# A change to a kernel

A Trainium2 kernel in Tile for eight cores. Each change is traced through the code before it is run; then its result is given, and at the end why.

## The inputs

From the reference program:

~~~python
kernel_name = 'mk_seq_preln_d1_jaxref_r4_4c3b13'
_drawn_inputs = setup_float32
def setup_float32(seed: int=0):
    np.random.seed(seed)
    _w = jnp.asarray
    def _L0_attn_setup():
        import jax, jax.numpy as jnp
        import numpy as np
        B, L, D = (8, 1024, 256)
        EPS = 1e-05
        key = jax.random.key(0)
        ks = jax.random.split(key, 8)
        s = 0.02
        return {'x': jax.random.normal(ks[0], (B, L, D), dtype=jnp.float32), 'decay': jnp.full((D,), 0.9, dtype=jnp.float32), 'Wr': jax.random.normal(ks[1], (D, D), dtype=jnp.float32) * s, 'br': jnp.zeros((D,), dtype=jnp.float32), 'Wg': jax.random.normal(ks[2], (D, D), dtype=jnp.float32) * s, 'bg': jnp.zeros((D,), dtype=jnp.float32), 'Wo': jax.random.normal(ks[3], (D, D), dtype=jnp.float32) * s, 'bo': jnp.zeros((D,), dtype=jnp.float32), 'ln_w': jnp.ones((D,), dtype=jnp.float32), 'ln_b': jnp.zeros((D,), dtype=jnp.float32)}
    _L0_attn_in = _L0_attn_setup()
    def _L0_ffn_setup():
        import jax, jax.numpy as jnp
        import numpy as np
        NUM_HEADS = 16
        TOP_K = 2
        key = jax.random.key(0)
        ks = jax.random.split(key, 5)
        B, S, D, E = (4, 512, 256, 8)
        scale = 0.02
        return {'x': jax.random.normal(ks[0], (B, S, D), dtype=jnp.float32), 'W_qkv': jax.random.normal(ks[1], (D, 3 * D), dtype=jnp.float32) * scale, 'b_qkv': jnp.zeros((3 * D,), dtype=jnp.float32), 'W_gate': jax.random.normal(ks[2], (D, E), dtype=jnp.float32) * scale, 'b_gate': jnp.zeros((E,), dtype=jnp.float32), 'W_experts': jax.random.normal(ks[3], (E, D, D), dtype=jnp.float32) * scale, 'b_experts': jnp.zeros((E, D), dtype=jnp.float32)}
    _L0_ffn_in = _L0_ffn_setup()
    _d = {'L0_attn_x': _L0_attn_in['x'], 'L0_attn_decay': _L0_attn_in['decay'], 'L0_attn_Wr': _L0_attn_in['Wr'], 'L0_attn_br': _L0_attn_in['br'], 'L0_attn_Wg': _L0_attn_in['Wg'], 'L0_attn_bg': _L0_attn_in['bg'], 'L0_attn_Wo': _L0_attn_in['Wo'], 'L0_attn_bo': _L0_attn_in['bo'], 'L0_attn_ln_w': _L0_attn_in['ln_w'], 'L0_attn_ln_b': _L0_attn_in['ln_b'], 'L0_ffn_W_qkv': _L0_ffn_in['W_qkv'], 'L0_ffn_b_qkv': _L0_ffn_in['b_qkv'], 'L0_ffn_W_gate': _L0_ffn_in['W_gate'], 'L0_ffn_b_gate': _L0_ffn_in['b_gate'], 'L0_ffn_W_experts': _L0_ffn_in['W_experts'], 'L0_ffn_b_experts': _L0_ffn_in['b_experts']}
    _x0 = _d['L0_attn_x']
    _d['L0_attn_x'] = jax.random.normal(jax.random.fold_in(jax.random.key(0), 1), (4, 2048, 256), dtype=_x0.dtype)
    del _x0
    return _d
def setup_float32(seed=0):
    import zlib
    import numpy as np
    out = dict(_drawn_inputs(seed))
    spreads = {'L0_attn_decay': (0.8999999761581421, 0.2),
     'L0_attn_br': (0.0, 0.1),
     'L0_attn_bg': (0.0, 0.447),
     'L0_attn_bo': (0.0, 0.1),
     'L0_attn_ln_w': (1.0, 0.2),
     'L0_attn_ln_b': (0.0, 0.1),
     'L0_ffn_b_qkv': (0.0, 0.1),
     'L0_ffn_b_gate': (0.0, 0.1),
     'L0_ffn_b_experts': (0.0, 0.349)}
    factors = {}
    for name, (base, spread) in spreads.items():
        noise = np.random.default_rng([zlib.crc32(name.encode()), seed]).standard_normal(out[name].shape)
        drawn = base * np.exp(spread * noise) if base else spread * noise
        out[name] = jnp.asarray(drawn.astype(out[name].dtype))
    for name, factor in factors.items():
        out[name] = (out[name] * factor).astype(out[name].dtype)
    return out
def setup_inputs():
    return {k: jnp.asarray(v).astype(jnp.bfloat16) for k, v in setup_float32(0).items()}
~~~

## The kernel

This version passes the check below. Parts that the changes do not touch are left out, as marked.

~~~python
from collections import deque
from contextlib import ExitStack
import numpy as np
from concourse import bass, mybir
BF = mybir.dt.bfloat16
F32 = mybir.dt.float32
ACT = mybir.ActivationFunctionType
OP = mybir.AluOpType
AX = mybir.AxisListType
ENG = mybir.EngineType
NC = 8
NB = 4
L = 2048
D = 256
TOK = L // NC
W = 64
T = TOK + W
H = 16
HD = 16
VW = 17
E = 8
EPS = 1e-5
NFLAG = 12
TIGHT = 2.0 ** -5
WIDE = 15.0
ITERS = 3
STEP = 3
SLOT = 1340
HOLD = -1
def input_shard_spec():
    return {}
def kernel(tc, ins, outs):
# ... lines 33 to 46 left out
    with ExitStack() as st:
        wp = st.enter_context(tc.sbuf_pool(name="work", bufs=2))
# ... lines 49 to 54 left out
        def big_psum(shape, dtype):
            n = 1
            for k in shape[1:]:
                n *= k
            t = scp.tile([128, 1536 if dtype == F32 else 3072], dtype, name="sc")
            a = t[:, 0:n]
            if len(shape) == 3:
                a = a.rearrange("p (a b) -> p a b", a=shape[1])
            return a
        def small_psum(shape, dtype):
            return mp.tile(shape, dtype, name="m")[:]
        identf = cp.tile([128, 128], F32, name="identf")
        ident = cp.tile([128, 128], BF, name="ident")
        g.memset(identf[:], 0.0)
        g.affine_select(out=identf[:], in_=identf[:], compare_op=OP.not_equal, fill=1.0, base=0, pattern=[[-1, 128]], channel_multiplier=1)
        nhalf = cp.tile([128, 3], F32, name="nhalf")
        v.memset(nhalf[:], -0.5)
        ones = cp.tile([1, 128], BF, name="ones")
        v.memset(ones[:], 1.0)
        v.tensor_copy(ident[:], identf[:])
        zeros = cp.tile([128, VW], BF, name="zeros")
        v.memset(zeros[:], 0.0)
        def load_x(b):
            xt = cp.tile([128, 2, D], BF, name="xt%d" % b)
            nc.sync.dma_start(out=xt[:], in_=x[b, bass.ds(pid * TOK, TOK), :].rearrange("(t p) d -> p t d", p=128))
            xw = cp.tile([W, D], BF, name="xw%d" % b)
            nc.sync.dma_start(out=xw[:], in_=x[b, bass.ds((pid * TOK + (L - W)) % L, W), :])
            return xt, xw
        def row(ap):
            return ap.rearrange("(o n) -> o n", o=1)
        wg = cp.tile([128, 2, D], BF, name="wg")
        wr = cp.tile([128, 2, D], BF, name="wr")
        wo = cp.tile([128, 2, D], BF, name="wo")
        def load_sq(t, n):
            nc.scalar.dma_start(out=t[:], in_=ins["L0_attn_" + n][:, :].rearrange("(c p) d -> p c d", p=128))
        cols = cp.tile([128, 5, 2], BF, name="cols")
        def load_col(e, i, n):
            e.dma_start(out=cols[:, i, :], in_=ins["L0_attn_" + n][:].rearrange("(c p) -> p c", p=128))
# ... lines 93 to 98 left out
        rmask = cp.tile([128, 1], F32, name="rmask")
# ... lines 100 to 102 left out
        eo = cp.tile([128, 2], F32, name="eo")
        nc.gpsimd.dma_start(out=eo[:], in_=eo_d[:, :])
        load_sq(wo, "Wo")
        wqkv = cp.tile([128, 2, 768], BF, name="wqkv")
        nc.sync.dma_start(out=wqkv[:], in_=ins["L0_ffn_W_qkv"][:, :].rearrange("(c p) n -> p c n", p=128))
        rows = cp.tile([1, 4, D], BF, name="rows")
# ... lines 109 to 111 left out
        wgate = cp.tile([128, 2, E], BF, name="wgate")
        nc.sync.dma_start(out=wgate[:], in_=ins["L0_ffn_W_gate"][:, :].rearrange("(c p) e -> p c e", p=128))
        bgate = cp.tile([1, E], BF, name="bgate")
        nc.sync.dma_start(out=bgate[:], in_=row(ins["L0_ffn_b_gate"][:]))
        bexp = cp.tile([E + 1, D], BF, name="bexp")
        nc.sync.dma_start(out=bexp[0:E, :], in_=ins["L0_ffn_b_experts"][:, :])
        nc.sync.dma_start(out=bexp[E:E + 1, :], in_=row(ins["L0_ffn_b_qkv"][2 * D:3 * D]))
        cTs = [cp.tile([E + 1, TOK], BF, name="cT%d" % i) for i in range(2)]
        wexp = cp.tile([128, 2, E, D], BF, name="wexp")
# ... lines 121 to 123 left out
        marks = cp.tile([128, NC, 2], F32, name="marks")
        g.memset(marks[:], 1.0)
        good = cp.tile([1, 1], mybir.dt.int32, name="good")
        avt = avp.tile([128, 2 * TOK], F32, name="avt")
        colf = cp.tile([128, 5, 2], F32, name="colf")
        br = colf[:, 2]
        bgh = cp.tile([128, 2], F32, name="bgh")
        th0 = cp.tile([128, 2], F32, name="th0")
        df = cp.tile([128, 2], F32, name="df")
        om2 = cp.tile([128, 2], F32, name="om2")
        om2m = cp.tile([128, 2], F32, name="om2m")
        dfb = cp.tile([128, 2, T], F32, name="dfb")
        qkbf = cp.tile([128, 4], F32, name="qkbf")
        qkbe = cp.tile([128, 2, 2], F32, name="qkbe")
        wgT = cp.tile([128, 2, D], BF, name="wgT")
        wrT = cp.tile([128, 2, D], BF, name="wrT")
        woT = cp.tile([128, 2, D], BF, name="woT")
        wot1 = cp.tile([128, 2, D], BF, name="wot1")
        woc = cp.tile([128, 2, D], BF, name="woc")
        crow = cp.tile([128, D], F32, name="crow")
        meanm = cp.tile([128, 128], BF, name="meanm")
        lnbb = cp.tile([128, 2, 128], BF, name="lnbb")
        wqk = cp.tile([128, 2, 4, 128], BF, name="wqk")
        bqk = cp.tile([1, 4, 128], BF, name="bqk")
        def transpose_weight(src, dst, scale=1.0):
            ps = big_psum([128, 2, D], BF)
            for c in range(2):
                for k in range(2):
                    pe.transpose(ps[:, c, k * 128:(k + 1) * 128], src[:, k, c * 128:(c + 1) * 128], ident[:])
            s.activation(dst[:], ps, ACT.Copy, scale=scale)
        def setup_decay():
            v.tensor_copy(colf[:, 0:3], cols[:, 0:3])
            s.activation(th0[:], colf[:, 0], ACT.Tanh, scale=0.5)
            v.tensor_scalar(bgh[:], colf[:, 1], 0.5, None, OP.mult)
            v.tensor_scalar(om2[:], th0[:], -0.25, 0.25, OP.mult, OP.add)
            v.tensor_scalar(om2m[:], om2[:], rmask[:], None, OP.mult)
            v.tensor_scalar(df[:], th0[:], 0.5, 0.5, OP.mult, OP.add)
            for c in range(2):
                g.tensor_copy(dfb[:, c, :], df[:, c:c + 1].to_broadcast([128, T]))
        def setup_wo():
            transpose_weight(wo, woT)
            g.tensor_copy(colf[:, 3:5], cols[:, 3:5])
            g.memset(meanm[:], 1.0 / D)
            for c in range(2):
                s.activation(wot1[:, c, :], woT[:, c, :], ACT.Copy, scale=colf[:, 3, c:c + 1])
                g.tensor_copy(lnbb[:, c, :], cols[:, 4, c:c + 1].to_broadcast([128, 128]))
            yield
            ps = small_psum([128, 2, D], F32)
            for c in range(2):
                pe.matmul(ps[:, 0, 0:D], lhsT=meanm[:], rhs=wot1[:, c, :], start=(c == 0), stop=(c == 1))
            for c in range(2):
                pe.matmul(ps[:, 1, 0:D], lhsT=lnbb[:, c, :], rhs=woT[:, c, :], start=(c == 0), stop=False)
            pe.matmul(ps[:, 1, 0:D], lhsT=ones[:], rhs=rows[:, 0, :], start=False, stop=True)
            s.activation(crow[:], ps[:, 1, 0:D], ACT.Copy)
            for c in range(2):
                v.tensor_tensor(woc[:, c, :], wot1[:, c, :], ps[:, 0, 0:D], OP.subtract)
                yield
        def setup_qk():
# ... lines 182 to 189 left out
            for a in range(4):
                pe.matmul(ps[:, a:a + 1], lhsT=bqk[:, a, :], rhs=ones[:, 0:1], start=True, stop=True)
            s.activation(qkbf[:], ps, ACT.Copy)
            for e in range(2):
                g.tensor_scalar(qkbe[:, e, :], qkbf[:, 0:2], eo[:, e:e + 1], None, OP.mult)
# ... lines 195 to 198 left out
        def spin(n):
            if "to" not in warm:
                warm["to"] = small_psum([128, 512], F32)
            for _ in range(n):
                pe.matmul(warm["to"], lhsT=ident[:], rhs=wg[:].rearrange("p a b -> p (a b)"), start=True, stop=True)
        def rsqrt(var, n):
            a = wp.tile([128, n], F32, name="rsa%d" % n)
            v.tensor_scalar(a[:], var, EPS, None, OP.add)
            r = wp.tile([128, n], F32, name="rsr%d" % n)
            g.tensor_tensor(r[:], a[:], nhalf[:, 0:n], OP.pow)
            return r
        def layer1(b, S):
            first = b == 0
            psum = big_psum if first else small_psum
            def pair(shape):
                if first:
                    return [psum(shape, F32) for _ in range(2)]
                t = psum([128, 2, shape[1]], F32)
                return [t[:, 0, :], t[:, 1, :], t]
            xt, xw = xs[b]
            stt = wp.tile([128, 3, 6], F32, name="st1")
            mv = wp.tile([128, 3, 2], F32, name="mv1")
            g.memset(mv[:], 1.0)
            for i in range(2):
                v.bn_stats(stt[:, i, :], xt[:, i, :])
            v.bn_stats(stt[0:W, 2, :], xw[:])
            for i in range(2):
                v.bn_aggr(mv[:, i, :], stt[:, i, :])
            v.bn_aggr(mv[0:W, 2, :], stt[0:W, 2, :])
            rstd = rsqrt(mv[:, :, 1], 3)
            yield 0, 1600, 900, 1
            xn = wp.tile([128, 3, D], BF, name="xn1")
            for i in (0, 1, 2):
                n = 128 if i < 2 else W
                src = xt[:, i, :] if i < 2 else xw[:]
                v.tensor_scalar(xn[0:n, i, :], src, mv[0:n, i, 0:1], rstd[0:n, i:i + 1], OP.subtract, OP.mult)
            yield 0, 500
            xT = wp.tile([128, 2, T], BF, name="xT1")
            ps = psum([128, 2, T], BF)
            for c in range(2):
                cs = slice(c * 128, (c + 1) * 128)
                for i in range(2):
                    pe.transpose(ps[:, c, W + i * 128:W + (i + 1) * 128], xn[:, i, cs], ident[:])
                pe.transpose(ps[:, c, 0:W], xn[0:W, 2, cs], ident[0:W, 0:W])
            for c in range(2):
                if first and c == 1:
                    s.activation(xT[:, c, :], ps[:, c, :], ACT.Copy)
                else:
                    v.tensor_copy(xT[:, c, :], ps[:, c, :])
            yield 300, 500
            a = wp.tile([128, 2, T], F32, name="a")
            th = wp.tile([128, 2, T], F32, name="th")
            u = wp.tile([128, 2, T], F32, name="u")
            hs = [wp.tile([128, 2, T + 1], BF, name="h%d" % i) for i in range(2)]
            for h in hs:
                g.memset(h[:, :, 0:1], 0.0)
            for c in range(2):
                cs = slice(c * 128, (c + 1) * 128)
                zp = psum([128, T], F32)
                for k in range(2):
                    pe.matmul(zp, lhsT=wgT[:, k, cs], rhs=xT[:, k, :], start=(k == 0), stop=(k == 1))
                if not first:
                    zs = wp.tile([128, T], F32, name="zs%d" % c)
                    v.tensor_copy(zs[:], zp)
                    zp = zs[:]
                    yield 270, 400, SLOT + 500, 1
                s.activation(th[:, c, :], zp, ACT.Tanh, bias=bgh[:, c:c + 1], scale=0.5)
                v.tensor_scalar(a[:, c, 0:W], th[:, c, 0:W], om2m[:, c:c + 1], om2m[:, c:c + 1], OP.mult, OP.add)
                if first:
                    s.activation(a[:, c, W:T], th[:, c, W:T], ACT.Identity, bias=om2[:, c:c + 1], scale=om2[:, c:c + 1])
                else:
                    v.tensor_scalar(a[:, c, W:T], th[:, c, W:T], om2[:, c:c + 1], om2[:, c:c + 1], OP.mult, OP.add)
                v.scalar_tensor_tensor(u[:, c, :], xT[:, c, :], br[:, c:c + 1], a[:, c, :], OP.subtract, OP.mult)
                yield 0, 900, 300, c
            for c in range(2):
                v.tensor_tensor_scan(hs[0][:, c, 1:T + 1], dfb[:, c, :], u[:, c, :], 0.0, OP.mult, OP.add)
            yield 0, 1450, 0
            cur = hs[0]
            for it in range(ITERS):
                new = hs[(it + 1) % 2]
                if it == ITERS - 1:
                    xc = wp.tile([128, 2, D], F32, name="xc")
                    g.tensor_tensor(xc[:], xt[:], crow[:, None, :].to_broadcast([128, 2, D]), OP.add)
                if first:
                    pts = [psum([128, T], F32) for _ in range(2)]
                    for k in range(2):
                        for c, pt in enumerate(pts):
                            if k == 0:
                                pe.matmul(pt, lhsT=ident[:], rhs=xT[:, c, :], start=True, stop=False)
                            pe.matmul(pt, lhsT=wrT[:, k, c * 128:(c + 1) * 128], rhs=cur[:, k, 0:T], start=False, stop=(k == 1))
                for c in range(2):
                    cs = slice(c * 128, (c + 1) * 128)
                    if first:
                        pt = pts[c]
                    else:
                        pt = psum([128, T], F32)
                        pe.matmul(pt, lhsT=ident[:], rhs=xT[:, c, :], start=True, stop=False)
                        for k in range(2):
                            pe.matmul(pt, lhsT=wrT[:, k, cs], rhs=cur[:, k, 0:T], start=False, stop=(k == 1))
                    v.scalar_tensor_tensor(u[:, c, :], pt, br[:, c:c + 1], a[:, c, :], OP.subtract, OP.mult)
                    if c == 0 and not first:
                        yield 400, 480
                for c in range(2):
                    v.tensor_tensor_scan(new[:, c, 1:T + 1], dfb[:, c, :], u[:, c, :], 0.0, OP.mult, OP.add)
                yield 400, 1950, 0, 0, 480
                cur = new
            if first:
                setup_qk()
            yp = psum([128, 2, D], BF)
            for i in range(2):
                for c in range(2):
                    pe.transpose(yp[:, i, c * 128:(c + 1) * 128], cur[:, c, W + 1 + i * 128:W + 1 + (i + 1) * 128], ident[:])
            sty = wp.tile([128, 2, 6], F32, name="sty")
            mvy = wp.tile([128, 2, 2], F32, name="mvy")
# ... lines 313 to 318 left out
            x1 = wp.tile([128, 2, D], F32, name="x1")
            st2 = wp.tile([128, 2, 6], F32, name="st2")
            mv2 = wp.tile([128, 2, 2], F32, name="mv2")
            ops = pair([128, D])
            for i, op in enumerate(ops[0:2]):
                for c in range(2):
                    pe.matmul(op, lhsT=cur[:, c, W + 1 + i * 128:W + 1 + (i + 1) * 128], rhs=woc[:, c, :], start=(c == 0), stop=(c == 1))
            for i, op in enumerate(ops[0:2]):
                v.scalar_tensor_tensor(x1[:, i, :], op, rstdy[:, i:i + 1], xc[:, i, :], OP.mult, OP.add)
            for i in range(2):
                v.bn_stats(st2[:, i, :], x1[:, i, :])
            for i in range(2):
                v.bn_aggr(mv2[:, i, :], st2[:, i, :])
            rstd2 = rsqrt(mv2[:, :, 1], 2)
            yield 520, 1800, 800, 1, 830
            xn2 = wp.tile([128, 2, D], BF, name="xn2")
            for i in range(2):
                v.tensor_scalar(xn2[:, i, :], x1[:, i, :], mv2[:, i, 0:1], rstd2[:, i:i + 1], OP.subtract, OP.mult)
            yield 0, 450
            tp = psum([128, 2, TOK], BF)
            for c in range(2):
                for i in range(2):
                    pe.transpose(tp[:, c, i * 128:(i + 1) * 128], xn2[:, i, c * 128:(c + 1) * 128], ident[:])
            xT2 = wp.tile([128, 2, TOK], BF, name="xT2")
            for c in range(2):
                if first and c == 1:
                    s.activation(xT2[:, c, :], tp[:, c, :], ACT.Copy)
                else:
                    v.tensor_copy(xT2[:, c, :], tp[:, c, :])
            yield 220, 450
            vpay = wp.tile([128, 2 * H * VW], BF, name="vpay")
            v3 = vpay[:, 0:2 * H * VW].rearrange("p (a h w) -> p a h w", a=2, h=H)
            g.memset(v3[:, :, :, HD:HD + 1], 1.0)
            kpay = wp.tile([128, 2, TOK], BF, name="kpay")
            kps = pair([128, TOK])
            for gr, kp in enumerate(kps[0:2]):
                for c in range(2):
                    pe.matmul(kp, lhsT=wqk[:, c, 2 + gr, :], rhs=xT2[:, c, :], start=(c == 0), stop=(c == 1))
            for gr, kp in enumerate(kps[0:2]):
                if not first:
                    if gr == 0:
                        v.tensor_tensor(kpay[:], kps[2], qkbf[:, 2:4, None].to_broadcast([128, 2, TOK]), OP.add)
                elif gr == 1:
                    s.activation(kpay[:, gr, :], kp, ACT.Identity, bias=qkbf[:, 2 + gr:3 + gr])
                else:
                    v.tensor_scalar(kpay[:, gr, :], kp, qkbf[:, 2 + gr:3 + gr], None, OP.add)
            if not first:
                yield 520, 620
            kall = kvp.tile([128, NC, 2, TOK], BF, name="kall")
            vall = kvp.tile([128, NC, 2 * H * VW], BF, name="vall")
            def values():
                vps = pair([128, D])
                for i, vp in enumerate(vps[0:2]):
                    for c in range(2):
                        pe.matmul(vp, lhsT=xT2[:, c, i * 128:(i + 1) * 128], rhs=wqkv[:, c, 2 * D:3 * D], start=(c == 0), stop=(c == 1))
                for i, vp in enumerate(vps[0:2]):
                    if not first:
                        if i == 0:
                            v.tensor_copy(v3[:, :, :, 0:HD], vps[2].rearrange("p i (h w) -> p i h w", h=H))
                    elif i == 1:
                        s.activation(v3[:, i, :, 0:HD], vp.rearrange("p (h w) -> p h w", h=H), ACT.Copy)
                    else:
                        v.tensor_copy(v3[:, i, :, 0:HD], vp.rearrange("p (h w) -> p h w", h=H))
            if not first:
                values()
            with tc.collective(replica_groups=group, shared_outs=[kall[:], vall[:]], sems=2) as cc:
                ksem, vsem = cc.sems
                cc.remote_dma_broadcast_einops(kall[:].rearrange("p r a b -> p r (a b)"), kpay[:].rearrange("p a b -> p (a b)"), remote_sem=ksem, repeat="R p f -> S p R f")
                if first:
                    values()
                cc.remote_dma_broadcast_einops(vall[:], vpay[:], remote_sem=vsem, repeat="R p f -> S p R f")
# ... lines 390 to 392 left out
            q2 = kvp.tile([128, 2, 2, TOK], BF, name="q2")
            qps = pair([128, TOK])
            for gr, qp in enumerate(qps[0:2]):
                for c in range(2):
                    pe.matmul(qp, lhsT=wqk[:, c, gr, :], rhs=xT2[:, c, :], start=(c == 0), stop=(c == 1))
            for gr, qp in enumerate(qps[0:2]):
                for e in range(2):
                    if not first:
                        if gr == 0:
                            v.scalar_tensor_tensor(q2[:, e], qps[2], eo[:, e:e + 1], qkbe[:, e, :, None].to_broadcast([128, 2, TOK]), OP.mult, OP.add)
                    elif e == 1:
                        s.activation(q2[:, e, gr, :], qp, ACT.Identity, bias=qkbe[:, 1, gr:gr + 1], scale=eo[:, 1:2])
                    else:
                        v.tensor_scalar(q2[:, e, gr, :], qp, qkbf[:, gr:gr + 1], eo[:, e:e + 1], OP.add, OP.mult)
            S.update(x1=x1, xT2=xT2, kall=kall, vall=vall, q2=q2, kpay=kpay, h=cur, hp=hs[(ITERS + 1) % 2])
            yield 520, 1250
        def moe(b, S):
            xT2, x1 = S["xT2"], S["x1"]
            gp = small_psum([128, 2, E], F32)
            for i in range(2):
                for c in range(2):
                    pe.matmul(gp[:, i, :], lhsT=xT2[:, c, i * 128:(i + 1) * 128], rhs=wgate[:, c, :], start=(c == 0), stop=False)
                pe.matmul(gp[:, i, :], lhsT=ones[:], rhs=bgate[:], start=False, stop=True)
            lg = wp.tile([128, 2, E], F32, name="lg")
            v.tensor_copy(lg[:], gp)
            top = wp.tile([128, 2, 8], F32, name="top")
            for i in range(2):
                v.max(top[:, i, :], lg[:, i, :])
            ex = wp.tile([128, 2, E], F32, name="ex")
            v.tensor_tensor(ex[:], lg[:], top[:, :, 0:1].to_broadcast([128, 2, E]), OP.subtract)
            msk = wp.tile([128, 2, E], F32, name="msk")
            v.tensor_tensor(msk[:], lg[:], top[:, :, 1:2].to_broadcast([128, 2, E]), OP.is_ge)
            yield 60, 650, 1400, 1, 100
            s.activation(ex[:], ex[:], ACT.Exp)
            sm = wp.tile([128, 2], F32, name="sm")
            v.tensor_reduce(sm[:], ex[:], AX.X, OP.add)
            v.tensor_tensor(ex[:], ex[:], msk[:], OP.mult)
            v.reciprocal(sm[:], sm[:])
            cf = wp.tile([128, 2, E], F32, name="cf")
            v.tensor_tensor(cf[:], ex[:], sm[:, :, None].to_broadcast([128, 2, E]), OP.mult)
            cb = wp.tile([128, 2, E], BF, name="cb")
            v.tensor_copy(cb[:], cf[:])
            yield 0, 750, 500
            tp = small_psum([E, 2, 128], BF)
            for i in range(2):
                pe.transpose(tp[:, i, :], cb[:, i, :], ident[:])
            cT = cTs[b % 2]
            v.tensor_copy(cT[0:E, :].rearrange("e (a b) -> e a b", a=2), tp)
            yield 110, 220
            mps = small_psum([128, 2, D], F32)
# ... lines 443 to 445 left out
            base = wp.tile([128, 2, D], F32, name="base")
            v.tensor_tensor(base[:], mps, x1[:], OP.add)
            S["base"] = base
            yield 214, 620
            for e in range(0, E, 2):
                for i in range(2):
                    mps = small_psum([128, 2 * D], F32)
                    for c in range(2):
                        pe.matmul(mps, lhsT=xT2[:, c, i * 128:(i + 1) * 128], rhs=wexp[:, c, e:e + 2, :].rearrange("p e d -> p (e d)"), start=(c == 0), stop=(c == 1))
                    for k in range(2):
                        v.scalar_tensor_tensor(base[:, i, :], mps[:, k * D:(k + 1) * D], cf[:, i, e + k:e + k + 1], base[:, i, :], OP.mult, OP.add)
                    yield 520, 950, -900
            S["moe"] = True
        def quad_out(S, q):
            avs = wp.tile([128, TOK], BF, name="avs")
            v.tensor_copy(avs[:], avt[:, (q % 2) * TOK:(q % 2 + 1) * TOK])
            yield 0, 350
            tp = small_psum([128, 2, 128], BF)
            for i in range(2):
                pe.transpose(tp[:, i, :], avs[:, i * 128:(i + 1) * 128], ident[:])
            tv = tp.rearrange("p i (j w) -> p i j w", j=4)
            rec = wp.tile([128, 2, 4, 1], F32, name="rec")
            v.reciprocal(rec[:], tv[:, :, :, HD:HD + 1])
            on = wp.tile([128, 2, 4 * HD], F32, name="on%d" % q)
# ... lines 470 to 475 left out
            part = t[:, :, lo:lo + 64]
            v.tensor_tensor(part, on[:], S["base"][:, :, q * 64:(q + 1) * 64], OP.add)
            S["done"] = S.get("done", 0) + 1
            yield 0, 220
        def flags(b, S):
            yield 0, 1, 10 * SLOT, 1
            f = S["flags"] = wp.tile([128, NFLAG], BF, name="flags")
# ... lines 483 to 485 left out
            dh = wp.tile([128, 2, T], BF, name="dh")
            g.tensor_tensor(dh[:], h[:, :, 1:T + 1], hp[:, :, 1:T + 1], OP.subtract)
            yield 0, 1, 3000, 1
            v.tensor_reduce(f[:, 4:6], dh[:], AX.X, OP.max, apply_absolute_value=True)
# ... lines 490 to 497 left out
            fall = wp.tile([128, NC, NFLAG], BF, name="fall")
# ... lines 499 to 506 left out
            if b == NB - 1:
                sb = wp.tile([128, 2 * NC], BF, name="marksb")
# ... lines 509 to 511 left out
                low = wp.tile([1, 1], F32, name="low")
                v.tensor_reduce(low[:], col, AX.X, OP.add)
                v.tensor_scalar(good[:], low[:], 32.0, None, OP.mult)
                yield 60, 300, 0
        def judge(fl):
            lim = wp.tile([128, NC, 2], F32, name="lim")
            v.tensor_scalar(lim[:], fl[:, :, 6:8], TIGHT, 1e-30, OP.mult, OP.add)
            ok = wp.tile([128, NC, 2], F32, name="ok")
            v.tensor_tensor(ok[:], fl[:, :, 4:6], lim[:], OP.is_le)
            v.tensor_tensor(marks[:], marks[:], ok[:], OP.mult)
            yield
            jump = wp.tile([128, 2, NC - 1, 2], F32, name="jump")
            v.tensor_tensor(jump[:, 0], fl[:, 0:NC - 1, 0:2], fl[:, 1:NC, 2:4], OP.subtract)
            v.tensor_tensor(jump[:, 1], fl[:, 1:NC, 2:4], fl[:, 0:NC - 1, 0:2], OP.subtract)
            for k in range(2):
                v.tensor_tensor(ok[:, 0:NC - 1], jump[:, k], lim[:, 0:NC - 1], OP.is_le)
                v.tensor_tensor(marks[:, 0:NC - 1], marks[:, 0:NC - 1], ok[:, 0:NC - 1], OP.mult)
            yield
            big = wp.tile([128, NC // 2, 4], F32, name="big")
# ... lines 531 to 537 left out
        def gather(b, src, lo, hi):
            n = hi - lo
            oall = wp.tile([128, NC, 2 * n], BF, name="oall%d" % n)
            with tc.collective(replica_groups=group, shared_outs=[oall[:]], sems=1) as cc:
                (recv,) = cc.sems
                cc.remote_dma_broadcast_einops(oall[:], src[:].rearrange("p i d -> p (i d)"), remote_sem=recv, repeat="R p f -> S p R f")
                cc.wait_inc(recv, 16, acquire=[oall[:]])
            nc.sync.dma_start(out=out[b, :, lo:hi].rearrange("(r i p) d -> p (r i) d", i=2, p=128), in_=oall[:].rearrange("p r (i d) -> p (r i) d", i=2))
        def finish(b, S):
            for n, t in S["ob"]:
                while S.get("done", 0) < n:
                    yield 0, 0, 0, 1
                gather(b, t, D * n // 4 - t.shape[2], D * n // 4)
            yield 0, 0, 0, 1
        states = [dict() for _ in range(NB)]
        l1 = layer1(0, states[0])
        next(l1)
        setup_decay()
        transpose_weight(wg, wgT)
        for _ in range(4):
            next(l1)
        transpose_weight(wr, wrT, -1.0)
        for _ in range(2):
            next(l1)
        swo = setup_wo()
        next(swo)
        next(l1)
        next(swo)
        next(l1)
        next(swo)
        for _ in l1:
            pass
        spin(4)
        steps = []
        for b in range(NB):
            for q in range(4):
                tiles = [(r, j) for r in range(NC) for j in range(4)]
                for t0 in range(0, len(tiles), STEP):
                    steps.append((b, q, tiles[t0:t0 + STEP]))
        scs, prs = {}, {}
        def qk(n, busy=0):
            b, q, part = steps[n]
            gr, e = divmod(q, 2)
            S = states[b]
            sc = scs[n] = scp.tile([128, STEP, 512], F32, name="sc")
            for _ in range(busy):
                pe.matmul(sc[:, 0, :], lhsT=ident[:], rhs=wqkv[:, 0, 0:512], start=True, stop=True)
            for i in range(2):
                for k, (r, j) in enumerate(part):
                    js = slice(32 * j, 32 * j + 32)
                    pe.matmul(sc[:, k, i * TOK:(i + 1) * TOK], lhsT=S["kall"][js, r, gr, i * 128:(i + 1) * 128], rhs=S["q2"][js, e, gr, :], start=(i == 0), stop=(i == 1), tile_position=(32 * j, 0), skip_group_check=True)
        def exp(n):
            m = len(steps[n][2])
            pr = prs[n] = pp.tile([128, STEP, 512], BF, name="pr")
            s.activation(pr[:, 0:m, :], scs.pop(n)[:, 0:m, :], ACT.Exp, scale=0.25)
        def av(n, busy=0):
            b, q, part = steps[n]
            pr = prs.pop(n)
            for i in range(2):
                for _ in range(i * busy):
                    j = part[0][1]
                    pe.matmul(avt[32 * j:32 * j + VW, (q % 2) * TOK:(q % 2 + 1) * TOK], lhsT=zeros[:], rhs=wqkv[:, 0, 0:TOK], start=False, stop=False, tile_position=(0, 32 * j), skip_group_check=True)
                for k, (r, j) in enumerate(part):
                    h = q * 4 + j
                    vv = states[b]["vall"][:, r, (i * H + h) * VW:(i * H + h + 1) * VW]
                    pe.matmul(avt[32 * j:32 * j + VW, (q % 2) * TOK:(q % 2 + 1) * TOK], lhsT=vv, rhs=pr[:, k, i * TOK:(i + 1) * TOK], start=(r == 0 and i == 0), stop=(r == NC - 1 and i == 1), tile_position=(0, 32 * j), skip_group_check=True)
        class Work:
            def __init__(self, gen, light=False):
                self.gen, self.ready, self.light = gen, 0, light
        urgent, l1q, moeq, lowq = [], [], [], []
        plan = {"dve": 0, "bank": 0, "held": None}
        def advance(qu, w, now):
            try:
                y = next(w.gen)
            except StopIteration:
                qu.remove(w)
                return 0
            cost, dve, lat, w.light, evac = y + (0, 0, y[1])[len(y) - 2:]
            if cost == HOLD:
                plan["held"] = w
                plan["more"] = 1
                w.ready = now + SLOT + 1
                return dve
            if plan["held"] is w:
                plan["held"], plan["bank"] = None, now + 600
                plan["more"] = 2
            start = max(plan["dve"], now + cost + 100)
            if dve:
                plan["dve"] = start + dve
            w.ready = start + dve + lat if dve else now + 1
            if cost:
                plan["bank"] = start + evac
            return cost
        def background(now):
            spent = 0
            for qu, n in ((urgent, 9), (l1q, 1), (moeq, 1), (lowq, 1)):
                for w in qu[0:n]:
                    while w in qu and w.ready <= now:
                        if not w.light and plan["held"] is not w and (spent or plan["held"] or plan["bank"] > now + 40):
                            break
                        spent += advance(qu, w, now)
            return spent
        spent = 300
        turn, done_av = False, 0
        qk(0)
        qk(1)
        spin(3)
        for n, (b, q, part) in enumerate(steps):
            if n == 0 or steps[n - 1][0] != b:
                if b + 1 < NB:
                    states[b]["ob"] = [(4, wp.tile([128, 2, D], BF, name="ob"))]
                else:
                    states[b]["ob"] = [(3, wp.tile([128, 2, 192], BF, name="ob3")), (4, wp.tile([128, 2, 64], BF, name="ob1"))]
# ... lines 651 to 660 left out
            if n + 2 < len(steps):
                qk(n + 2, 2 if pause else 0)
                if n == 0:
                    spin(4)
                    warm.clear()
            turn = False
            most = n if n + 1 == len(steps) else n - 1
            fill = plan.pop("more", 0) + (2 if spent < 200 or n < 8 else 1 if spent < 400 else 0)
            while not pause and not turn and done_av <= most and (done_av < most + 2):
                k = done_av
# ... lines 671 to 676 left out
            spent = background(n * SLOT)
        now = len(steps) * SLOT
        while urgent or moeq or lowq:
            now += SLOT
            background(now)
    def safe():
        N = NB * L
        xf = x.rearrange("b l d -> (b l) d")
        of = out.rearrange("b l d -> (b l) d")
        x1d = nc.dram_tensor("x1_all", [N, D], F32)[:, :]
# ... lines 687 to 689 left out
        with ExitStack() as st:
# ... lines 691 to 694 left out
            hT = kp.tile([128, 2, N], BF, name="s_hT")
            heads = kp.tile([128, 8], F32, name="s_heads")
            nc.sync.dma_start(out=heads[:], in_=head_d[:, :])
            ones5 = kp.tile([1, 512], BF, name="s_ones")
            v.memset(ones5[:], 1.0)
            def norm(src, dst, rstd_only=False):
                stt = sp.tile([128, 6], F32, name="s_st")
                mv = sp.tile([128, 2], F32, name="s_mv")
                v.bn_stats(stt[:], src)
                v.bn_aggr(mv[:], stt[:])
                r = sp.tile([128, 1], F32, name="s_r")
                v.tensor_scalar(mv[:, 1:2], mv[:, 1:2], EPS, None, OP.add)
                g.tensor_tensor(r[:], mv[:, 1:2], nhalf[:, 0:1], OP.pow)
                if dst is not None:
                    v.tensor_scalar(dst, src, mv[:, 0:1], r[:], OP.subtract, OP.mult)
                return r
            def flip(src, dst):
                tp = ps.tile([128, 2, 128], BF, name="s_tp")
                for c in range(2):
                    pe.transpose(tp[:, c, :], src[:, c * 128:(c + 1) * 128], ident[:])
                v.tensor_copy(dst, tp[:])
            with tc.sbuf_pool(name="s_rec", bufs=1) as rp:
                xT = rp.tile([128, 2, N], BF, name="s_xT")
                a = rp.tile([128, 2, N], F32, name="s_a")
                with tc.For_i(0, N, 128) as i:
                    xt = sp.tile([128, D], BF, name="s_x")
                    nc.sync.dma_start(out=xt[:], in_=xf[bass.ds(i, 128), :])
                    xn = sp.tile([128, D], BF, name="s_xn")
                    norm(xt[:], xn[:])
                    flip(xn, xT[:, :, bass.ds(i, 128)])
                with tc.For_i(0, N, 512) as i:
                    for c in range(2):
                        zp = ps.tile([128, 512], F32, name="s_mm")
                        for k in range(2):
                            pe.matmul(zp[:], lhsT=wgT[:, k, c * 128:(c + 1) * 128], rhs=xT[:, k, bass.ds(i, 512)], start=(k == 0), stop=(k == 1))
                        th = sp.tile([128, 512], F32, name="s_th")
                        s.activation(th[:], zp[:], ACT.Tanh, bias=bgh[:, c:c + 1], scale=0.5)
                        v.tensor_scalar(a[:, c, bass.ds(i, 512)], th[:], om2[:, c:c + 1], om2[:, c:c + 1], OP.mult, OP.add)
                hf = rp.tile([128, 2, NB], F32, name="s_hf")
                hb = rp.tile([128, 2, NB], BF, name="s_hb")
                u = rp.tile([128, 2, NB], F32, name="s_u")
                v.memset(hf[:], 0.0)
                v.memset(hb[:], 0.0)
                xv, av, hv = (t[:].rearrange("p c (b l) -> p c b l", b=NB) for t in (xT, a, hT))
                with tc.For_i(0, L, 8) as t0:
                    for t in range(8):
                        now = bass.ds(t0 + t, 1)
                        for c in range(2):
                            p = ps.tile([128, NB], F32, name="s_p%d" % c)
                            pe.matmul(p[:], lhsT=ident[:], rhs=xv[:, c, :, now].rearrange("p b o -> p (b o)"), start=True, stop=False)
                            for k in range(2):
                                pe.matmul(p[:], lhsT=wrT[:, k, c * 128:(c + 1) * 128], rhs=hb[:, k, :], start=False, stop=(k == 1))
                            v.scalar_tensor_tensor(u[:, c, :], p[:], br[:, c:c + 1], av[:, c, :, now].rearrange("p b o -> p (b o)"), OP.subtract, OP.mult)
                            v.scalar_tensor_tensor(hf[:, c, :], hf[:, c, :], df[:, c:c + 1], u[:, c, :], OP.mult, OP.add)
                        v.tensor_copy(hb[:], hf[:])
                        for c in range(2):
                            v.tensor_copy(hv[:, c, :, now].rearrange("p b o -> p (b o)"), hf[:, c, :])
            with tc.For_i(0, N, 128) as i:
                y = sp.tile([128, 2, 128], BF, name="s_y")
                v.tensor_copy(y[:], hT[:, :, bass.ds(i, 128)])
                yt = ps.tile([128, 2, 128], BF, name="s_tp")
# ... lines 756 to 758 left out
                op = ps.tile([128, 512], F32, name="s_mm")
                for c in range(2):
                    pe.matmul(op[:, 0:D], lhsT=y[:, c, :], rhs=woc[:, c, :], start=(c == 0), stop=(c == 1))
                xt = sp.tile([128, D], BF, name="s_x")
                nc.sync.dma_start(out=xt[:], in_=xf[bass.ds(i, 128), :])
                x1 = sp.tile([128, D], F32, name="s_x1")
# ... lines 765 to 767 left out
                xn = sp.tile([128, D], BF, name="s_xn")
                norm(x1[:], xn[:])
                flip(xn, hT[:, :, bass.ds(i, 128)])
            kT = kp.tile([128, 2, L], BF, name="s_kT")
            vt = kp.tile([128, 16, D], BF, name="s_v")
            bq = rows[:, 1:4, :].rearrange("o a n -> o (a n)")
            for b in range(NB):
                for gr in range(2):
                    for n in range(0, L, 512):
                        p = ps.tile([128, 512], F32, name="s_mm")
# ... lines 778 to 781 left out
                for t in range(16):
                    p = ps.tile([128, 512], F32, name="s_mm")
# ... lines 784 to 787 left out
                with tc.For_i(b * L, (b + 1) * L, 128) as i:
                    xc = sp.tile([128, 2, 128], BF, name="s_xc")
                    v.tensor_copy(xc[:], hT[:, :, bass.ds(i, 128)])
                    acc = sp.tile([128, D], F32, name="s_x1")
                    nc.sync.dma_start(out=acc[:], in_=x1d[bass.ds(i, 128), :])
                    p = ps.tile([128, 512], F32, name="s_mm")
# ... lines 794 to 796 left out
                    lg, ex, top, sm = (sp.tile([128, k], F32, name="s_g%d" % j) for j, k in enumerate((E, E, 8, 1)))
# ... lines 798 to 805 left out
                    cb = sp.tile([128, E], BF, name="s_cb")
                    v.tensor_copy(cb[:], ex[:])
                    tp = ps.tile([128, 2, 128], BF, name="s_tp")
                    pe.transpose(tp[0:E, 0, :], cb[:], ident[:])
                    ct = sp.tile([E, 128], BF, name="s_ct")
                    v.tensor_copy(ct[:], tp[0:E, 0, :])
                    p = ps.tile([128, 512], F32, name="s_mm")
                    pe.matmul(p[:, 0:D], lhsT=ct[:], rhs=bexp[0:E, :], start=True, stop=True)
                    v.tensor_tensor(acc[:], acc[:], p[:, 0:D], OP.add)
                    for e in range(E):
                        p = ps.tile([128, 512], F32, name="s_mm")
# ... lines 817 to 819 left out
                    qT = sp.tile([128, 2, 128], F32, name="s_qT")
                    for gr in range(2):
                        p = ps.tile([128, 512], F32, name="s_mm")
# ... lines 823 to 826 left out
                    on = sp.tile([128, D], BF, name="s_on")
                    for h in range(H):
                        qm = sp.tile([128, 128], BF, name="s_qm")
                        v.tensor_scalar(qm[:], qT[:, h // 8, :], heads[:, h % 8:h % 8 + 1], None, OP.mult)
                        pr = sp.tile([128, L], BF, name="s_pr")
                        part = sp.tile([128, 2], F32, name="s_part")
                        sc = [ps2.tile([128, L // 2], F32, name="s_sc%d" % k) for k in range(2)]
# ... lines 834 to 837 left out
                        m = sp.tile([128, 1], F32, name="s_m")
# ... lines 839 to 842 left out
                        rs = sp.tile([128, 1], F32, name="s_rs")
                        v.tensor_reduce(rs[:], pr[:], AX.X, OP.add)
                        v.reciprocal(rs[:], rs[:])
                        ov = ps.tile([128, 512], F32, name="s_mm")
                        for t in range(16):
                            tp = ps.tile([128, 2, 128], BF, name="s_tp")
                            pe.transpose(tp[:, 0, :], pr[:, t * 128:(t + 1) * 128], ident[:])
                            pt = sp.tile([128, 128], BF, name="s_pt")
# ... lines 851 to 859 left out
~~~

## The check

Each version is built for the chip and then run in the instruction-level simulator with its race detector on. The run must end, and the outputs must be finite and agree with the reference within bounds. A version can fail by a data race, a semaphore race, a deadlock, NaN or inf, wrong values, a read of memory that it has not written, or a refusal by the build. The simulator fills memory that was never written with NaN and refuses most reads of bytes that still belong to an earlier tile. Tile gives a tile its slot at its first write; tiles of one tag take their slots in the order in which the code first writes them, while other ready work may be reordered; a deadlock over slots is found when the kernel is built.

## Change 1, to the kernel above

~~~diff
--- before.py
+++ after.py
@@ -234,22 +234,31 @@
                 v.tensor_scalar(xn[0:n, i, :], src, mv[0:n, i, 0:1], rstd[0:n, i:i + 1], OP.subtract, OP.mult)
             yield 0, 500
             xT = wp.tile([128, 2, T], BF, name="xT1")
-            ps = psum([128, 2, T], BF)
+            if first:
+                pts = [psum([128, T], BF) for _ in range(2)]
+            else:
+                ps = psum([128, 2, T], BF)
+                pts = [ps[:, 0, :], ps[:, 1, :]]
             for c in range(2):
                 cs = slice(c * 128, (c + 1) * 128)
                 for i in range(2):
-                    pe.transpose(ps[:, c, W + i * 128:W + (i + 1) * 128], xn[:, i, cs], ident[:])
-                pe.transpose(ps[:, c, 0:W], xn[0:W, 2, cs], ident[0:W, 0:W])
+                    pe.transpose(pts[c][:, W + i * 128:W + (i + 1) * 128], xn[:, i, cs], ident[:])
+                pe.transpose(pts[c][:, 0:W], xn[0:W, 2, cs], ident[0:W, 0:W])
             for c in range(2):
                 if first and c == 1:
-                    s.activation(xT[:, c, :], ps[:, c, :], ACT.Copy)
+                    s.activation(xT[:, c, :], pts[c], ACT.Copy)
                 else:
-                    v.tensor_copy(xT[:, c, :], ps[:, c, :])
+                    v.tensor_copy(xT[:, c, :], pts[c])
             yield 300, 500
             a = wp.tile([128, 2, T], F32, name="a")
             th = wp.tile([128, 2, T], F32, name="th")
             u = wp.tile([128, 2, T], F32, name="u")
             hs = [wp.tile([128, 2, T + 1], BF, name="h%d" % i) for i in range(2)]
+            if first:
+                w0 = wp.tile([128, 2, T], F32, name="w0")
+                for c in range(2):
+                    v.tensor_scalar(w0[:, c, 0:W], xT[:, c, 0:W], br[:, c:c + 1], om2m[:, c:c + 1], OP.subtract, OP.mult)
+                    v.tensor_scalar(w0[:, c, W:T], xT[:, c, W:T], br[:, c:c + 1], om2[:, c:c + 1], OP.subtract, OP.mult)
             for h in hs:
                 g.memset(h[:, :, 0:1], 0.0)
             for c in range(2):
@@ -263,13 +272,17 @@
                     zp = zs[:]
                     yield 270, 400, SLOT + 500, 1
                 s.activation(th[:, c, :], zp, ACT.Tanh, bias=bgh[:, c:c + 1], scale=0.5)
+                if first:
+                    v.scalar_tensor_tensor(u[:, c, :], th[:, c, :], 1.0, w0[:, c, :], OP.add, OP.mult)
+                    continue
                 v.tensor_scalar(a[:, c, 0:W], th[:, c, 0:W], om2m[:, c:c + 1], om2m[:, c:c + 1], OP.mult, OP.add)
-                if first:
-                    s.activation(a[:, c, W:T], th[:, c, W:T], ACT.Identity, bias=om2[:, c:c + 1], scale=om2[:, c:c + 1])
-                else:
-                    v.tensor_scalar(a[:, c, W:T], th[:, c, W:T], om2[:, c:c + 1], om2[:, c:c + 1], OP.mult, OP.add)
+                v.tensor_scalar(a[:, c, W:T], th[:, c, W:T], om2[:, c:c + 1], om2[:, c:c + 1], OP.mult, OP.add)
                 v.scalar_tensor_tensor(u[:, c, :], xT[:, c, :], br[:, c:c + 1], a[:, c, :], OP.subtract, OP.mult)
                 yield 0, 900, 300, c
+            if first:
+                for c in range(2):
+                    s.activation(a[:, c, 0:W], th[:, c, 0:W], ACT.Identity, bias=om2m[:, c:c + 1], scale=om2m[:, c:c + 1])
+                    s.activation(a[:, c, W:T], th[:, c, W:T], ACT.Identity, bias=om2[:, c:c + 1], scale=om2[:, c:c + 1])
             for c in range(2):
                 v.tensor_tensor_scan(hs[0][:, c, 1:T + 1], dfb[:, c, :], u[:, c, :], 0.0, OP.mult, OP.add)
             yield 0, 1450, 0
@@ -335,16 +348,20 @@
             for i in range(2):
                 v.tensor_scalar(xn2[:, i, :], x1[:, i, :], mv2[:, i, 0:1], rstd2[:, i:i + 1], OP.subtract, OP.mult)
             yield 0, 450
-            tp = psum([128, 2, TOK], BF)
+            if first:
+                tps = [psum([128, TOK], BF) for _ in range(2)]
+            else:
+                tp = psum([128, 2, TOK], BF)
+                tps = [tp[:, 0, :], tp[:, 1, :]]
             for c in range(2):
                 for i in range(2):
-                    pe.transpose(tp[:, c, i * 128:(i + 1) * 128], xn2[:, i, c * 128:(c + 1) * 128], ident[:])
+                    pe.transpose(tps[c][:, i * 128:(i + 1) * 128], xn2[:, i, c * 128:(c + 1) * 128], ident[:])
             xT2 = wp.tile([128, 2, TOK], BF, name="xT2")
             for c in range(2):
                 if first and c == 1:
-                    s.activation(xT2[:, c, :], tp[:, c, :], ACT.Copy)
+                    s.activation(xT2[:, c, :], tps[c], ACT.Copy)
                 else:
-                    v.tensor_copy(xT2[:, c, :], tp[:, c, :])
+                    v.tensor_copy(xT2[:, c, :], tps[c])
             yield 220, 450
             vpay = wp.tile([128, 2 * H * VW], BF, name="vpay")
             v3 = vpay[:, 0:2 * H * VW].rearrange("p (a h w) -> p a h w", a=2, h=H)
@@ -557,8 +574,6 @@
         for _ in range(4):
             next(l1)
         transpose_weight(wr, wrT, -1.0)
-        for _ in range(2):
-            next(l1)
         swo = setup_wo()
         next(swo)
         next(l1)
@@ -624,7 +639,7 @@
             start = max(plan["dve"], now + cost + 100)
             if dve:
                 plan["dve"] = start + dve
-            w.ready = start + dve + lat if dve else now + 1
+            w.ready = start + dve + 120 + lat if dve else now + 1
             if cost:
                 plan["bank"] = start + evac
             return cost
~~~

### Trace

1. The diff, hunk by hunk.
 - Hunk 1a: for `first`, the xT transposes go to two tiles of tag "sc" (`pts`) instead of one. The other batches take two views of one `small_psum` tile.
 - Hunk 1b: a new work tile `w0`, [128, 2, 320] F32, is written by four `v.tensor_scalar` from `xT`, `br`, `om2m` and `om2`.
 - Hunk 2: for `first`, `u` becomes `(th + 1) * w0`, and `continue` skips the rest of the gate body. The tile `a` is written after the loop by four `s.activation`.
 - Hunk 3: the xT2 transposes are split the same way, through `tps`.
 - Hunk 4: the driver loses `for _ in range(2): next(l1)` after `transpose_weight(wr, wrT, -1.0)`.
 - Hunk 5: `w.ready` gains 120. No semaphore is named anywhere.

2. Hunk 1a, shapes and banks. `big_psum([128, T], BF)` allocates 3072 bf16 = 6144 bytes, three 2 KiB banks, and returns `t[:, 0:320]`. The two-dimensional shape skips the rearrange. The slices `pts[c][:, 64:192]`, `[:, 192:320]` and `[:, 0:64]` cover columns 0 to 319 exactly. Each transpose output has an even count and starts at byte 128, 384 or 0, all multiples of 4, so the PSUM page's warning about pairs of 2-byte slots is met. Do two live "sc" tiles fit? Iteration 0 already holds two through `pts = [psum([128, T], F32) for _ in range(2)]`, and the main loop issues `qk(0)` and `qk(1)` before either is consumed, so two slots exist. Both new tiles are fully written before either copy, and neither needs a third slot to be released. For the other batches `ps[:, 0, :]` and `ps[:, 1, :]` are the old addresses.

3. Hunk 1b, operands. `br = colf[:, 2]`, and `setup_decay` writes `colf[:, 0:3]`, `om2` and `om2m` before the generator reaches this line, since only the first `next(l1)` precedes `setup_decay()`. The scalars are [128, 1] F32, both of one dtype, as the Trainium skill's VectorE page requires. `xT` is written in full by the two copies above: c = 0 by `v.tensor_copy`, c = 1 by `s.activation`. The vector engine's read of the c = 1 half crosses engines, and Tile orders it by the tile's access history. The growth is 2 × 320 × 4 = 2560 bytes per slot, 5120 for two. The pool total cannot be formed from the printed lines.

4. Hunk 2, arithmetic. The old form is a = om2·th + om2 and u = (xT − br)·a. The new form is u = (th + 1)·((xT − br)·om2), the same value up to F32 rounding, with `om2m` on columns 0 to 63 as before. For `first`, `th` is written over all T columns before `u` reads it. The later writes of `a` cover 0:W and W:T for both c, using `Identity` with pointer scale and bias, as the old code did for W:T. Iteration 0 reads `a` after these in program order. This part closes.

5. Hunk 2, control flow. The line `yield 0, 900, 300, c` stands at the end of the gate loop. With `first` true, `continue` jumps past it for c = 0 and c = 1, and the other yield in that loop sits under `if not first`. So batch 0's generator loses two yields. Old list: 1 after rstd, 2 after xn1, 3 after xT1, 4 and 5 in the gates, 6 after the first scan, 7, 8 and 9 after iterations 0, 1 and 2. New list: 1, 2, 3, then 4 after the first scan, and 5, 6, 7 after iterations 0, 1 and 2. No line is left out of this stretch.

6. The driver by hand, old code. `next(l1)` stops at 1. Then `setup_decay()` and the transposition of wg run. Four more calls reach yield 5, the end of the gates. `transpose_weight(wr, wrT, -1.0)` runs. Two more calls pass the scan and iteration 0. So `wrT` was written before iteration 0 was traced.

7. The driver by hand, new code. `next(l1)` stops at 1. `setup_decay()` and `transpose_weight(wg, wgT)` run. The loop `for _ in range(4): next(l1)` then goes: first trip to 2, second to 3, third through gates and scan to 4, fourth through all of iteration 0 to 5. Only after that does `transpose_weight(wr, wrT, -1.0)` run.

8. Does iteration 0 touch `wrT`? With `first`, its body holds `pe.matmul(pt, lhsT=wrT[:, k, c * 128:(c + 1) * 128], rhs=cur[:, k, 0:T], start=False, stop=(k == 1))`, traced four times, for k and c in 0, 1. All of `wrT`, [128, 2, 256], is read there.

9. Could something else have written `wrT` first? The printed writer is `s.activation(dst[:], ps, ACT.Copy, scale=scale)` inside `transpose_weight`, called for `wrT` once, after the four trips. The tile is created by `cp.tile([128, 2, D], BF, name="wrT")`; that call writes nothing. The DMA fills `wr`, a different tile. Left-out lines cannot be quoted, but the one visible call that produces `wrT` stands after the reads.

10. Could scheduling repair it? Dependencies come from access history in traced order. A read traced before the first write gets no read-after-write edge from it; the later write would instead have to follow the read. So the matmuls are not made to follow the activation that fills `wrT`, and a slot given at first write does not exist yet for those reads either. The four reads find bytes nobody wrote under this name.

11. The remaining order. After `wrT`, `next(swo)`, `next(l1)` (iteration 1), `next(swo)` writing `crow`, `next(l1)` (iteration 2, reading `crow` for `xc`), and `next(swo)` match the old sequence. The two removed calls thus keep the overall count right, and only the position of `wrT` is off. `wgT` and `dfb` are written before their readers.

12. Hunk 3: `tps[c]` is [128, 256] bf16, covered by two 128-column transposes, with both read after writing. Hunk 5 only delays host-side planning; `while urgent or moeq or lowq` still advances `now` by SLOT. Both close.

13. Forecast. One fault stands, met on every schedule: iteration 0 of batch 0 uses `wrT` as the stationary operand before the only visible write of it. It should show itself as a read of never-written memory, before NaN could reach an output. A build error over the tile without a slot, or NaN reported first, are the lesser possibilities.

Verdict before the run: it reads memory that it has not written, or goes out of bounds (chance of passing: 3 in 100).

### Result

The version read memory that it had not written, or went out of bounds.

~~~text
concourse.bass_interp.WorkerFailure: Worker process crashed during simulation: 1 (exit code 1), 2 (exit code 1), 3 (exit code 1), 4 (exit code 1), 5 (exit code 1), 6 (exit code 1), 7 (exit code 1), 8 (exit code 1)
Worker 1 raised RuntimeError: Attempt to read data for sbuf tensor wrT_200 (id: 45) accessed memory that's uninitialized
(The other workers' errors are in this exception's `raised`, and on stderr.)
~~~

## Trying a fix

Steps 7 and 8 found this fault: the sbuf tensor wrT_200 (id: 45) of worker 1's message is the `wrT` that iteration 0 reads ahead of its only printed writer. That writer has to be traced after the first scan and before iteration 0, which then needs its own `next(l1)`.

~~~diff
--- before.py
+++ after.py
@@ -572,7 +572,8 @@
         setup_decay()
         transpose_weight(wg, wgT)
-        for _ in range(4):
+        for _ in range(3):
             next(l1)
         transpose_weight(wr, wrT, -1.0)
+        next(l1)
         swo = setup_wo()
         next(swo)
~~~

Three trips now stop after the first scan, `wrT` is filled, and one more call traces iteration 0, so its four reads follow the write. The setup of `wo` again starts after iteration 0 and `crow` still precedes iteration 2. The build had already placed `w0`, so space is unlikely to fail. The extra "sc" tile is drained at once by its copy. A later fault hidden by the crash is the main remaining risk. Chance of passing: 92 in 100.

The patched version passed the check.

The pass confirms that `wrT` is now written before iteration 0 (not run on a chip). The patch cures the fault, gives up no hunk, and no other printed place needs it. "has to be traced after the first scan" and "needs its own `next(l1)`" are false: any place before iteration 0 fills `wrT`, and `crow` would precede iteration 2 without that call. The patch adds no "sc" tile to change 1: it only moves the one that `transpose_weight` takes. No run tested a hunk alone.

## Why change 1 failed

The deciding rule is that, outside a run-time loop, Tile's access history orders a read behind a write only if that write is traced before it; it follows from what step 10 cites, and the run agrees. Before the change, the two gate yields protected these lines by ending the fifth call ahead of the scan. A chip would meet the fault too: by the code, iteration 0 would multiply by stale SBUF bytes. How far the two later iterations would correct the result was not run.

The trace in hindsight. Steps 5 to 9 decided it, and they hold. Step 10's side remark that the slot "does not exist yet for those reads" is not borne out, and step 13's doubt about a build error is answered, both by the message: the build produced a program, and the simulator refused a read of a placed tensor. The two-slot inference of step 2 agrees with the patched version, which keeps that hunk and passed. Step 9 leaned partly on left-out lines holding no earlier writer, and the message confirms it.

To carry over. When a change removes or skips a `yield` in a generator that a driver steps by counted `next` calls, recount which setup call each stop precedes, and check that every tile read in the newly reached stretch has been written by then.
